# A change to a kernel

A Trainium2 kernel in raw Bass. Each change is traced through the code before it is run; then its result is given, and at the end why.

## The inputs

From the reference program:

~~~python
kernel_name = 'mk_seq_postln_d1_jaxref_r4_720aa2'
~~~

The reference program's inputs, by name, type and shape:

~~~text
L0_attn_x: float32 [8, 512, 256]
L0_attn_Wqkv: float32 [768, 256]
L0_attn_bqkv: float32 [768]
L0_attn_Wout: float32 [256, 256]
L0_attn_bout: float32 [256]
L0_attn_Wimp: float32 [1, 256]
L0_attn_bimp: float32 [1]
L0_attn_Walpha: float32 [16, 256]
L0_attn_balpha: float32 [16]
L0_attn_spike_threshold: float32 []
L0_attn_log_k: float32 [16]
L0_attn_qk_scale: float32 []
L0_ffn_ln1_g: float32 [256]
L0_ffn_ln1_b: float32 [256]
L0_ffn_ln2_g: float32 [256]
L0_ffn_ln2_b: float32 [256]
L0_ffn_Wq: float32 [256, 256]
L0_ffn_Wk: float32 [256, 256]
L0_ffn_Wv: float32 [256, 256]
L0_ffn_Wo: float32 [256, 256]
L0_ffn_Wg: float32 [256, 8]
L0_ffn_W1: float32 [8, 256, 1024]
L0_ffn_b1: float32 [8, 1024]
L0_ffn_W2: float32 [8, 1024, 256]
L0_ffn_b2: float32 [8, 256]
~~~

## The kernel

This version passes the check below. Parts that the changes do not touch are left out, as marked.

~~~python
from contextlib import ExitStack
from math import factorial, log
import concourse.bass as bass
from concourse import mybir
ALU = mybir.AluOpType
ACT = mybir.ActivationFunctionType
AX = mybir.AxisListType
F32 = mybir.dt.float32
F16 = mybir.dt.float16
BF16 = mybir.dt.bfloat16
P = 128
EPS = 1e-5
MASKED = 1e30
LOG_OFFSET = 0.92431640625
# ... lines 15 to 18 left out
LOG_FLOOR = log(LOG_GAIN * (1.0 + 1e-6 + LOG_OFFSET))
SINH = [1.0 / factorial(2 * k + 1) for k in range(8)]
def build(nc, a, out):
    x_d = a["L0_attn_x"]
    B, T, C = x_d.shape
    H = a["L0_attn_log_k"].shape[0]
    D = C // H
    E, _, F = a["L0_ffn_W1"].shape
    NT = T // P
    N = B * NT
    CH = C // P
    FC = F // P
    HPC = H // CH
    G = 4
    NG = H // G
    R3 = 3 * D
# ... lines 35 to 41 left out
    assert D == 16 and NT == 4 and T == 512 and H == 16 and C == 256 and SW == 1280
    x_t = x_d.rearrange("b (t p) c -> b p t c", p=P)
    out_t = out.rearrange("b (t p) c -> b p t c", p=P)
    ROWS = 2 * P
    SLOTS = N + E - 1
    x2_d = nc.dram_tensor("x2_scratch", [B, P, NT, C], F32, kind="Internal").ap()
    BLOCKS = 2 * SLOTS
    SCALE = 128.0
    PER_E = CH * F
    PIECE = F
    WPIECES = 2 * E * PER_E // PIECE
    wp_d = nc.dram_tensor("weight_planes", [4, P, E * PER_E], F16, kind="Internal").ap()
    xm_d = nc.dram_tensor("rows_scratch", [N, P, C], F32, kind="Internal").ap()
    yr_d = nc.dram_tensor("results_scratch", [2 * N + BLOCKS, P, C], F32, kind="Internal").ap()
    with ExitStack() as top:
        def sem(name):
            return top.enter_context(nc.semaphore(name))
        def sb(ctx, name, shape, dt=F32):
            return ctx.enter_context(nc.sbuf_tensor(name, shape, dt))
        X = sb(top, "X", [P, N, C])
        ident = sb(top, "ident", [P, P])
        identb = sb(top, "identb", [P, P], BF16)
        epsc = sb(top, "epsc", [P, 1])
        mis = top.enter_context(nc.psum_tensor("misc", [P, 512], F32))
        setup_pool = sem("setup_pool")
        passed = sem("passed")
        with ExitStack() as ctx:
            SUB = 4
# ... lines 70 to 76 stand in the diff
            SHIFT = 64.0
            KEEP = 1700
            POS = {0: (0, 0), 1: (512, 0), 3: (896, 384), 2: (1024, 0)}
            WT = sb(ctx, "WT", [P, CH, WCOL])
            WOT = sb(ctx, "WOT", [P, CH, C])
            mask = sb(ctx, "mask", [P, P], BF16)
            identh = sb(ctx, "identh", [P, P], F16)
            shiftc = sb(ctx, "shiftc", [P, P], F16)
            bias = sb(ctx, "bias", [P, WCOL])
            bout = sb(ctx, "bout", [P, C])
            thr = sb(ctx, "thr", [P, 1])
            s2 = sb(ctx, "s2", [P, 1])
            rcurv = sb(ctx, "rcurv", [P, H])
            XI = sb(ctx, "XI", [P, NT, C])
            XR = sb(ctx, "XRa", [P, NT, C])
            xT = sb(ctx, "xT", [P, CH, T])
            QK = sb(ctx, "QK", [P, NT, QKW])
            SQ = sb(ctx, "SQ", [P, NT, 2 * H, D])
            HY = SQ
            QE = XI
            AI = sb(ctx, "AI", [P, 2, NT, H + 1])
            st = sb(ctx, "st", [P, 10, NT * 2 * H])
            stat = sb(ctx, "stat", [P, NT, 5 * H])
            root = stat
            gsc = sb(ctx, "gsc", [P, 2, 2, NT, H])
            spk = sb(ctx, "spk", [P, 3, NT])
# ... lines 103 to 109 stand in the diff
            PT = sb(ctx, "PTa", [P, NPT, SW])
            DG = sb(ctx, "DG", [P, 2, NT, P], F16)
            mn = sb(ctx, "mn", [P, 2, NT])
            yT = sb(ctx, "yTa", [P, T])
            Y = sb(ctx, "Y", [P, 2, NT, C])
            YT = xT
            rin = sb(ctx, "rin", [P, NT, G])
            bst = sb(ctx, "bst", [P, NT, 6])
            mv = sb(ctx, "mv", [P, NT, 2])
            sd = sb(ctx, "sd", [P, 2, NT])
            rn = sb(ctx, "rna", [P, 2, NT])
            mP = [ctx.enter_context(nc.psum_tensor(f"mP{i}", [P, 512], F32)) for i in range(2)]
            SeP = [ctx.enter_context(nc.psum_tensor(f"SeP{i}", [P, 512], F32)) for i in range(2)]
            tP = [ctx.enter_context(nc.psum_tensor(f"tPa{i}", [P, 512], F32)) for i in range(2)]
            avP = ctx.enter_context(nc.psum_tensor("avP", [P, 512], F32))
            planes_d = nc.dram_tensor("planes_a_scratch", [2, 2, 4 * CH, P, T], F16, kind="Internal").ap()
            WL = PT[:, :, :].rearrange("p g w -> p (g w)")
            WQR = WL[:, 0:6 * C].rearrange("p (r c) -> p r c", r=6)
# ... lines 128 to 138 left out
            with nc.Block() as block:
# ... lines 140 to 145 left out
                @block.scalar
                def _(act):
                    act.dma_start(lk, a["L0_attn_log_k"].partition_broadcast(P)).then_inc(a_c_loaded, 16)
                    act.dma_start(s2[:, :], a["L0_attn_qk_scale"].partition_broadcast(P)).then_inc(a_c_loaded, 16)
                    act.dma_start(thr[:, :], a["L0_attn_spike_threshold"].partition_broadcast(P)).then_inc(a_c_loaded, 16)
                    act.dma_start(bias[:, 0:3 * C], a["L0_attn_bqkv"].partition_broadcast(P)).then_inc(a_c_loaded, 16)
                    act.dma_start(bias[:, 3 * C:3 * C + H], a["L0_attn_balpha"].partition_broadcast(P)).then_inc(a_c_loaded, 16)
                    act.dma_start(bias[:, 3 * C + H:], a["L0_attn_bimp"].partition_broadcast(P)).then_inc(a_c_loaded, 16)
                    act.dma_start(bout[:, :], a["L0_attn_bout"].partition_broadcast(P)).then_inc(a_c_loaded, 16)
                    act.wait_ge(sc_one, 1)
                    act.activation(st[:, 2, 0:H], st[:, 1, 0:H], ACT.Exp).then_inc(sc_exp, 1)
                    act.activation(sd[:, 0, 0:1], s2[:, :], ACT.Exp, scale=-1.0).then_inc(sc_exp, 1)
                    act.wait_ge(sc_one, 2)
                    act.activation(st[:, 4, 0:H], st[:, 3, 0:H], ACT.Ln).then_inc(sc_ln, 1)
                @block.gpsimd
                def _(pool):
                    pool.memset(ident[:, :], 0.0).then_inc(setup_pool, 1)
                    pool.memset(mask[:, :], 0.0).then_inc(setup_pool, 1)
# ... lines 164 to 186 stand in the diff
                        src = WQR[:, r, :] if r < 6 else WOR[:, r - 6, :]
                        if n >= 1:
                            pe.wait_ge(wt_free, n)
                        for k in range(CH):
                            mm = pe.transpose(mis[:, k * P:(k + 1) * P], src[:, k * P:(k + 1) * P], ident[:, :])
                        mm.then_inc(wt_full, 1)
                        n += 1
                    pe.wait_ge(wt_free, n)
                    for k in range(CH):
                        mm = pe.transpose(mis[:, k * 32:k * 32 + H + 1], WAR[0:H + 1, k * P:(k + 1) * P],
                                          ident[0:H + 1, 0:H + 1])
                    mm.then_inc(wt_full, 1)
                @block.vector
                def _(dve):
                    step = [0]
                    def chain(ins):
                        step[0] += 1
                        ins.then_inc(dve_a0, 1)
# ... lines 205 to 220 left out
                    for r in range(8):
                        dve.wait_ge(wt_full, r + 1)
                        dst = WT[:, :, r * P:(r + 1) * P] if r < 6 else WOT[:, :, (r - 6) * P:(r - 5) * P]
                        dve.tensor_copy(dst, mis[:, 0:C].rearrange("p (k c) -> p k c", k=CH)).then_inc(wt_free, 1)
# ... lines 225 to 244 left out
            staged = [sem(f"stage_full{i}") for i in range(STGS)]
# ... lines 246 to 251 left out
            se_full = sem("se_full")
# ... lines 253 to 257 left out
            yt_out = sem("yt_out_a")
            yr_full = sem("yr_full_a")
            yb_ready = sem("yb_ready")
            var_ready = sem("var_ready")
            sd_ready = sem("sd_ready")
            rn_ready = sem("rn_ready")
            x_ready = sem("x_ready")
            dve_a = sem("dve_a")
            PIECES = [("x", 0, -72), ("x", 1, -69), ("q", 0, -66), ("q", 1, -63), ("q", 2, -60), ("q", 3, -57), ("a", 0, -54),
                      ("k", 0, -51), ("k", 1, -48), ("e", 0, -45), ("e", 1, -42), ("v", 0, -39), ("v", 1, -36),
                      ("h", 0, -33), ("h", 1, -30), ("h", 2, -27), ("h", 3, -24), ("y", 0, 107), ("y", 1, 110),
                      ("w", 0, 113), ("w", 1, 116)]
            UNIT = {"e": 0, "k": CH, "h": 2 * CH}
            BEGIN = -84
            END = PERIOD * (B - 1) + 160
            def at_batch(n, offset):
                d = n - offset
                return d // PERIOD if d % PERIOD == 0 and 0 <= d // PERIOD < B else None
# ... lines 276 to 281 stand in the diff
                    return b
                b = at_batch(n, early)
                return b if b is not None and b + 3 >= B else None
            nth = {}
            units = {}
            for n in range(BEGIN, END):
                for kind, i, offset in PIECES:
                    b = at_batch(n, offset)
                    if b is not None:
                        nth[kind, i, b] = len(nth)
                        if kind in UNIT:
                            units[kind, i, b] = len(units)
            assert len(nth) == B * len(PIECES)
            def pieces(n, delay, kinds):
                return [(kind, i, at_batch(n - delay, offset)) for kind, i, offset in PIECES
                        if kind in kinds and at_batch(n - delay, offset) is not None]
            with nc.Block() as block:
                @block.sync
                def _(sp):
                    for n in range(BEGIN, END):
                        b = at_batch(n, -80)
                        if b is not None:
                            if b >= 1:
                                sp.wait_ge(pb_full, nth["e", 1, b - 1] + 1)
                            sp.dma_start(XI[:, :, :], x_t[b]).then_inc(x_loaded, 16)
                        b = at_batch(n, 90)
                        if b is not None:
                            if b >= 1:
                                sp.wait_ge(pb_out, nth["w", 1, b - 1] + 1)
                            sp.dma_start(XR[:, :, :], x_t[b]).then_inc(xr_loaded, 16)
# ... lines 312 to 343 stand in the diff
                        s, t = n // SUB, n % SUB
                        for kind, i, b in pieces(n, 2, "q"):
                            if i == 0 and b >= 1:
                                pool.wait_ge(pb_full, nth["h", 3, b - 1] + 1)
                            pool.wait_ge(pb_out, nth["q", i, b] + 1)
                            pool.tensor_tensor(SQ[:, i, :, :].rearrange("p h d -> p (h d)"), QK[:, i, :], QK[:, i, :],
                                               ALU.mult).then_inc(sq_ready, 1)
                        b = at_batch(n, -48)
                        if b is not None:
                            pool.wait_ge(qs_ready, b + 1)
                            if b >= 1:
                                pool.wait_ge(pb_full, nth["e", 1, b - 1] + 1)
                            for i in range(NT):
                                q3 = QK[:, i, :].rearrange("p (h d) -> p h d", d=D)
                                pool.tensor_tensor(QE[:, i, :].rearrange("p (h d) -> p h d", d=D), q3[:, 0:H, :],
                                                   st[:, 9, i * H:(i + 1) * H].unsqueeze(2).broadcast_to([P, H, D]),
                                                   ALU.mult).then_inc(qe_ready, 1)
                        for half in range(2):
                            b = at_batch(n, -39 + 2 * half)
                            if b is not None:
                                pool.wait_ge(root_ready, b + 1)
                                for i in range(2 * half, 2 * half + 2):
                                    q3 = QK[:, i, :].rearrange("p (h d) -> p h d", d=D)
                                    pool.tensor_tensor(HY[:, i, :, :], q3,
                                                       root[:, i, 0:2 * H].unsqueeze(2).broadcast_to([P, 2 * H, D]),
# ... lines 369 to 389 left out
                def _(act):
                    act.preload_act_table_set("natural_log_exp_and_others")
                    for n in range(BEGIN, END):
                        s, t = n // SUB, n % SUB
                        rooted = False
                        if t < 3 and 0 <= s < HEADS:
# ... lines 396 to 403 left out
                        if t < 3 and 0 <= h < HEADS:
                            xc = 3 * h + t
                            if t == 0 and h >= NPT:
                                act.wait_ge(av_full, (h - NPT) // G + 1)
# ... lines 408 to 411 left out
                        if t == 2 and 0 <= h < HEADS:
# ... lines 413 to 417 left out
                        if 0 <= h < HEADS:
# ... lines 419 to 425 left out
                        g = at_group(n, SUB * 10)
# ... lines 427 to 441 left out
                                    act.wait_ge(lo_ready, u - 1)
                                act.activation(QF[:, u % 2, :], mis[:, :], ACT.Copy).then_inc(pb_out, 1)
                        b = at_batch(n, -52)
                        if b is not None:
                            act.wait_ge(pb_out, nth["a", 0, b] + 1)
                            act.activation(AI[:, 1, :, :], AI[:, 0, :, :], ACT.Exp, scale=-1.0).then_inc(ea_ready, 1)
                        b = at_batch(n, -41)
                        if b is not None:
                            act.wait_ge(stat_ready, b + 1)
                            act.activation(root[:, :, :], stat[:, :, :], ACT.Sqrt).then_inc(root_ready, 1)
                            rooted = True
                        b = at_norm(n, 121, 151)
                        if b is not None:
                            act.wait_ge(var_ready, b + 1)
                            act.activation(sd[:, 0, :], mv[:, :, 1], ACT.Sqrt, bias=epsc[:, :]).then_inc(sd_ready, 1)
                            rooted = True
                        if rooted:
                            act.preload_act_table_set("natural_log_exp_and_others")
# ... lines 460 to 468 stand in the diff
                                           WT[:, k, QKW:QKW + C], start=(k == 0), stop=(k == CH - 1))
                        return mm
                    def output_rows(i, b, r):
                        for k in range(CH):
                            mm = pe.matmul(mis[:, r * C:(r + 1) * C], YT[:, k, (2 * i + r) * P:(2 * i + r + 1) * P],
                                           WOT[:, k, :], start=(k == 0), stop=(k == CH - 1))
                        return mm
                    def columns(n):
                        s, t = n // SUB, n % SUB
                        total = 0
                        if 0 <= s - 3 < HEADS:
                            total += W[NT - 1 - t] + P
                        if t < 3 and 0 <= s < HEADS:
                            total += sum(W[i] for i in REGIONS[t])
                        if t < 3 and 0 <= s - 5 < HEADS:
                            total += (T + 4 * 2 * P, T + 4 * 2 * P, 2 * P + 2 * 2 * P)[t]
                        for k in range(NT):
                            if at_group(n, SUB * 9 + k) is not None:
                                total += 4 * (T - k * P)
                        if at_group(n, SUB * 10 + 2) is not None:
                            total += NT * 2 * P
                        for kind, i, b in pieces(n, 0, "xqakevhyw"):
                            total += {"q": 4 * CH * T, "v": 4 * CH * C, "w": 4 * CH * C, "a": 8 * P}.get(kind, NT * 2 * P)
                        for kind, i, b in pieces(n, 1, "vw"):
                            total += 4 * CH * C
                        return total
                    for n in range(BEGIN, END):
                        s, t = n // SUB, n % SUB
                        h = s - 3
                        if 0 <= h < HEADS:
                            i = NT - 1 - t
                            tc = NT * h + t
                            if tc >= 2:
                                pe.wait_ge(comb_ready, tc - 1)
                            pe.matmul(SeP[tc % 2][:, 0:W[i]], op(h, 0, i * P, (i + 1) * P), op(h, 1, 0, W[i]), start=True, stop=False)
                            mm = pe.matmul(SeP[tc % 2][:, i * P:W[i]], identb[:, :], mask[:, :], start=False, stop=True)
# ... lines 505 to 512 stand in the diff
                            for i in REGIONS[t]:
                                mm = pe.matmul(mP[rc % 2][:, at:at + W[i]], op(s, 2, i * P, (i + 1) * P), op(s, 3, 0, W[i]),
                                               start=True, stop=True)
                                at += W[i]
                            mm.then_inc(m_full, 1)
                        h = s - 5
                        if t < 3 and 0 <= h < HEADS:
                            xc = 3 * h + t
                            if t == 0:
                                pe.wait_ge(dg_ready, h + 1)
                            if xc >= 2:
                                pe.wait_ge(p_ready, xc - 1)
                            first = True
                            for k in ([0], [1, 3], [2])[t]:
                                at = POS[k][1]
                                for i in range(k, NT):
                                    pe.matmul(tP[xc % 2][:, at + (i - k) * P:at + (i - k + 1) * P],
                                              YZ[:, h % NYZ, OFF[i] + k * P:OFF[i] + (k + 1) * P], ident[:, :],
                                              is_transpose=True, start=first, stop=False)
                                    first = False
                            for k in ([0], [1, 3], [2])[t]:
                                at = POS[k][1]
                                mm = pe.matmul(tP[xc % 2][:, at:at + T - k * P], shiftc[:, :],
# ... lines 536 to 538 left out
                        for k in range(NT):
                            g = at_group(n, SUB * 9 + k)
                            if g is None:
                                continue
                            b = g // NG
                            if k == 0:
                                if g >= 1:
                                    pe.wait_ge(yb_ready, g)
                                if g % NG == 0:
                                    pe.wait_ge(pb_out, nth["v", 1, b] + 1)
                                pe.wait_ge(p_ready, 3 * G * (g + 1))
                            for j in range(G):
                                at = POS[k][0]
                                mm = pe.matmul(avP[32 * j:32 * (j + 1), k * P:T], VS[:, b % 2, k, G * (g % NG) + j, :],
                                               PT[:, (G * g + j) % NPT, at:at + T - k * P], start=(k == 0), stop=(k == NT - 1))
                            if k == NT - 1:
                                mm.then_inc(av_full, 1)
                        g = at_group(n, SUB * 10 + 2)
# ... lines 557 to 561 left out
                        for kind, i, b in pieces(n, 0, "xqakevhyw"):
# ... lines 563 to 593 left out
                            elif kind == "y":
                                pe.wait_ge(yb_ready, NG * (b + 1))
# ... lines 596 to 604 left out
                        if 0 <= s < HEADS - 1:
                            spare = 3 * s + min(t + 1, 3)
                            for f in range((KEEP - columns(n)) // T):
# ... lines 608 to 612 left out
                def _(dve):
# ... lines 614 to 622 left out
                    for n in range(BEGIN, END):
                        s, t = n // SUB, n % SUB
                        h = s - 2
                        if t == 0 and 0 <= h < HEADS:
# ... lines 627 to 630 left out
                        if 0 <= h < HEADS:
# ... lines 632 to 636 left out
                            dve.wait_ge(se_full, tc + 1)
# ... lines 638 to 648 left out
                        if t == 1 and 0 <= h < HEADS:
# ... lines 650 to 652 left out
                        g = at_group(n, SUB * 10 + 3)
                        if g is not None:
                            dve.wait_ge(yr_full, g + 1)
                            b, at = g // NG, G * (g % NG) * D
                            if g % NG == 0 and b >= 2:
                                dve.wait_ge(x_ready, NT * (b - 1))
                            av = avP[:, :].rearrange("p (i j d) -> p i j d", i=NT, j=G)
                            chain(dve.reciprocal(rin[:, :, :], av[:, :, :, D]))
                            chain(dve.tensor_tensor(rin[:, :, :], rin[:, :, :],
                                                    spk[:, b % 3, :].unsqueeze(2).broadcast_to([P, NT, G]), ALU.mult))
                            dve.tensor_tensor(Y[:, b % 2, :, at:at + G * D].rearrange("p i (j d) -> p i j d", d=D),
                                              av[:, :, :, 0:D], rin[:, :, :].unsqueeze(3).broadcast_to([P, NT, G, D]),
                                              ALU.mult).then_inc(yb_ready, 1)
                        for kind, i, b in pieces(n, 1, "qa") + pieces(n, 2, "vw"):
# ... lines 667 to 675 left out
                            elif kind == "v":
                                if i == 0 and b >= 2:
                                    dve.wait_ge(av_full, NG * (b - 1))
                                for r in range(2):
                                    ins = dve.tensor_tensor(VS[:, b % 2, 2 * i + r, :, 0:D],
                                                            mis[:, r * C:(r + 1) * C].rearrange("p (h d) -> p h d", d=D),
                                                            bias[:, QKW:QKW + C].rearrange("p (h d) -> p h d", d=D), ALU.add)
# ... lines 683 to 757 left out
        with ExitStack() as ctx:
            NP = H // 2
            TP = 2 * NT
            PAIRS = B * NP
            GROUPS = B * NG
            TILES = PAIRS * TP
            LAG = 5 * TP
            AUG = R3 + 2
            SHIFT = 256.0
            RT = NT // 2
# ... lines 768 to 771 left out
            hT = sb(ctx, "hT", [P, 2, CH, T])
            QF = sb(ctx, "QF", [P, 2 * CH, T])
            HI = sb(ctx, "HIb", [P, 2 * CH, T], F16)
            LO = sb(ctx, "LOb", [P, 2 * CH, T], F16)
            STG = sb(ctx, "STGb", [P, 2, 2, NP, T], F16)
            VS = sb(ctx, "VS", [P, 2, NT, H, 32])
            PT = sb(ctx, "PT", [P, 4, 2, NT, T])
            NM = sb(ctx, "NM", [P, 2, 2 * TP])
            NMR = sb(ctx, "NMR", [2 * TP, 2, 2, P], F16)
            nmf = sb(ctx, "nmf", [2 * TP, P])
            yT = sb(ctx, "yT", [P, T])
            Y = sb(ctx, "Yb", [P, 2, NT, C])
            rin = sb(ctx, "rinb", [P, NT, G])
            YT = sb(ctx, "YTb", [P, CH, T])
# ... lines 786 to 788 left out
            WHI = X[:, 4:6, :].rearrange("p n c -> p (n c)").bitcast(F16)
            WLO = X[:, 6:8, :].rearrange("p n c -> p (n c)").bitcast(F16)
# ... lines 791 to 794 left out
            shift_d = nc.dram_tensor("shift_scratch", [2, 2, 2 * TP, P], F16, kind="Internal").ap()
            planes_d = nc.dram_tensor("planes_scratch", [2, 2, 2 * CH, P, T], F16, kind="Internal").ap()
# ... lines 797 to 799 left out
            bank = [mis, ctx.enter_context(nc.psum_tensor("bankb", [P, 512], F32))]
# ... lines 801 to 817 left out
            staged = [sem(f"staged{i}") for i in range(2)]
# ... lines 819 to 847 left out
            def at_group(n, step, t):
                d = n - slot(step, t)
                g = d // (2 * TP)
                return g if d % (2 * TP) == 0 and 0 <= g < GROUPS else None
# ... lines 852 to 854 left out
            def piece_of(k):
# ... lines 856 to 859 left out
                rows = FC // 2
                return a["L0_ffn_W2"][e].rearrange("(k p) c -> p k c", p=P)[:, rows * half:rows * (half + 1), :], 2, at
# ... lines 862 to 871 left out
            with nc.Block() as block:
                @block.sync
                def _(sp):
                    for n, name in enumerate(["Wq", "Wk", "Wv"]):
                        sp.dma_start(WQ[:, :, n * C:(n + 1) * C],
                                     a["L0_ffn_" + name].rearrange("(k p) c -> p k c", p=P)).then_inc(b_loaded, 16)
                    for n, name in enumerate(["ln1_g", "ln1_b", "ln2_g", "ln2_b"]):
# ... lines 879 to 882 left out
                    for n in range(BEGIN, END):
# ... lines 884 to 898 left out
                        g = at_group(n, 2, 7)
                        if g is not None:
                            sp.wait_ge(nmr_done, g + 1)
                            b, p0 = g // NG, 2 * (g % NG)
# ... lines 903 to 906 left out
                            for par in range(2):
                                row = 64 * par + R3
                                sp.dma_start(STG[row:row + 2, b % 2, 0, p0:p0 + 2, :],
                                             shift_d[g % 2, :, TP * par:TP * par + TP, :].rearrange("r (q i) t -> r q (i t)", q=2)).then_inc(shifted[g % 2], 16)
                        b = at_batch(n, -6, 0)
                        if b is not None:
                            if b >= 2:
                                sp.wait_ge(staged[b % 2], 192 * (b // 2))
                            sp.wait_ge(blo, 4 * b + 4)
                            sp.dma_start(planes_d[b % 2, 0].rearrange("u p t -> p u t"), HI[:, :, :]).then_inc(pl_stored, 16)
                            sp.dma_start(planes_d[b % 2, 1].rearrange("u p t -> p u t"), LO[:, :, :]).then_inc(pl_stored, 16)
                        for half in range(2):
# ... lines 919 to 922 left out
                            if b is not None:
# ... lines 924 to 929 left out
                                par = half
                                for jj, planes in [(0, (0, 0)), (1, (0, 1)), (2, (1, 0))]:
                                    for qk in range(2):
                                        src = planes_d[b % 2, planes[qk], 2 * qk:2 * qk + 2].rearrange("c (hh r d) t -> r d (c hh) t", r=2, d=D)
                                        dst = 64 * par + D * jj
                                        sp.dma_start(STG[dst:dst + D, b % 2, qk, :, :], src[par]).then_inc(staged[b % 2], 16)
# ... lines 936 to 945 left out
                def _(pool):
                    pool.memset(VS[:, :, :, :, :].rearrange("p s i h d -> p (s i h) d")[:, :, D:32], 0.0).then_inc(b_set, 1)
                    pool.wait_ge(b_set, 1)
                    pool.memset(VS[:, :, :, :, :].rearrange("p s i h d -> p (s i h) d")[:, :, D:D + 1], 1.0).then_inc(b_set, 1)
                    for n in range(BEGIN, END):
# ... lines 951 to 967 left out
                        for half in range(2):
                            b = at_batch(n, 20, 4 * half)
                            if b is not None:
                                rows = slice(RT * half, RT * (half + 1))
                                xr = X[:, NT * b + RT * half:NT * b + RT * (half + 1), :]
                                pool.wait_ge(bank_out, nth["w", half, b] + 1)
                                pool.tensor_tensor(X2[:, rows, :], X2[:, rows, :], xr, ALU.add).then_inc(x2_ready, 1)
# ... lines 975 to 977 left out
                                pool.tensor_tensor(RS[:, rows, :], X2[:, rows, :], xr, ALU.add).then_inc(rs_ready, 1)
# ... lines 979 to 986 left out
                def _(act):
                    for n in range(BEGIN, END):
# ... lines 989 to 995 left out
                        if 0 <= x < TILES:
                            p, kt, par = x // TP, x % TP // 2, x % 2
# ... lines 998 to 1000 left out
                            act.activation(PT[:, p % 4, par, kt, :], tP[x % 3][:, :], ACT.Exp).then_inc(exp_done, 1)
                        g = at_group(n, 8, 0)
# ... lines 1003 to 1015 left out
                        for kind, i, step, t in USES:
# ... lines 1017 to 1027 left out
                            elif kind == "q":
                                if b >= 1:
                                    act.wait_ge(blo, 4 * (b - 1) + i + 1)
                                act.activation(QF[:, i, :], src[:, :], ACT.Copy,
                                               scale=float(D) ** -0.5 if i < CH else 1.0).then_inc(bank_out, 1)
                            elif kind == "v":
                                if b >= 2:
                                    act.wait_ge(av_full, NG * (b - 1))
                                act.activation(VS[:, b % 2, RT * i:RT * (i + 1), :, 0:D].rearrange("p i h d -> p (i h) d"),
                                               src[:, :].rearrange("p (r d) -> p r d", d=D), ACT.Copy).then_inc(bank_out, 1)
# ... lines 1038 to 1051 left out
                def _(pe):
                    pe.wait_ge(b_set, 2)
                    def turned(dst, rows, k):
                        for i in range(NT):
                            mm = pe.transpose(dst[:, i * P:(i + 1) * P], rows(i)[:, k * P:(k + 1) * P], ident[:, :])
                        return mm
                    for n in range(BEGIN, END):
                        if 0 <= n < TILES:
                            p, i, par = n // TP, n % TP // 2, n % 2
                            b, q = p // NP, p % NP
                            if n % (NP * TP) == 0:
                                pe.wait_ge(staged[b % 2], 192 * (b // 2 + 1))
                            if n >= 2:
                                pe.wait_ge(max_done, n - 1)
                            base = 64 * par
                            pe.matmul(sP[n % 2][:, :], STG[base:base + R3, b % 2, 0, q, i * P:(i + 1) * P],
                                      STG[base:base + R3, b % 2, 1, q, :], start=True, stop=True).then_inc(s_full, 1)
                        x = n - LAG
                        if 0 <= x < TILES:
                            p, kt, par = x // TP, x % TP // 2, x % 2
# ... lines 1072 to 1077 left out
                            base = 64 * par
                            pe.matmul(tP[x % 3][:, :], STG[base:base + AUG, b % 2, 1, q, kt * P:(kt + 1) * P],
                                      STG[base:base + AUG, b % 2, 0, q, :], start=True, stop=True).then_inc(t_full, 1)
                        g = at_group(n, 2, 6)
# ... lines 1082 to 1088 left out
                        for kt in range(NT):
                            g = at_group(n, 7, 2 * kt)
                            if g is None:
                                continue
                            b = g // NG
                            if kt == 0:
# ... lines 1095 to 1097 left out
                                if g % NG == 0:
                                    pe.wait_ge(bank_out, nth["v", 1, b] + 1)
                                pe.wait_ge(exp_done, 2 * TP * (g + 1))
                            for j in range(G):
                                mm = pe.matmul(avP[32 * j:32 * (j + 1), :], VS[:, b % 2, kt, G * (g % NG) + j, :],
# ... lines 1103 to 1105 left out
                        g = at_group(n, 8, 2)
# ... lines 1107 to 1111 left out
                        for kind, i, step, t in USES:
# ... lines 1113 to 1118 left out
                            dst = bank[u % 2]
                            if kind == "h":
                                pe.wait_ge(xn1, NT * (b + 1))
                                mm = turned(dst, lambda r: XN[:, r, :], i)
                            elif kind == "q":
# ... lines 1124 to 1126 left out
                                for k in range(CH):
                                    mm = pe.matmul(dst[:, :], WQ[:, k, i * P:(i + 1) * P], hT[:, b % 2, k, :],
                                                   start=(k == 0), stop=(k == CH - 1))
                            elif kind == "v":
                                for r in range(RT):
                                    for k in range(CH):
                                        mm = pe.matmul(dst[:, r * C:(r + 1) * C], hT[:, b % 2, k, (RT * i + r) * P:(RT * i + r + 1) * P],
                                                       WQ[:, k, 2 * C:3 * C], start=(k == 0), stop=(k == CH - 1))
                            elif kind == "y":
                                pe.wait_ge(by_ready, NG * (b + 1))
                                mm = turned(dst, lambda r: Y[:, b % 2, r, :], i)
                            elif kind == "w":
                                pe.wait_ge(bank_out, nth["y", 1, b] + 1)
                                for r in range(RT):
                                    for k in range(CH):
                                        mm = pe.matmul(dst[:, r * C:(r + 1) * C], YT[:, k, (RT * i + r) * P:(RT * i + r + 1) * P],
                                                       WO[:, k, :], start=(k == 0), stop=(k == CH - 1))
                            elif kind == "m":
                                pe.wait_ge(xn2, NT * (b + 1))
                                mm = turned(dst, lambda r: X[:, NT * b + r, :], i)
                            else:
                                pe.wait_ge(bank_out, nth["m", 1, b] + 1)
                                for r in range(NT):
                                    for k in range(CH):
                                        mm = pe.matmul(dst[:, r * E:(r + 1) * E], YT[:, k, r * P:(r + 1) * P], WG[:, k, :],
# ... lines 1152 to 1154 left out
                def _(dve):
# ... lines 1156 to 1167 left out
                    for n in range(BEGIN, END):
                        if n == slot(-14, 4):
                            for par in range(2):
                                dve.memset(STG[64 * par + 32:64 * par + 64, :, 1, :, :], SHIFT).then_inc(stg_set, 1)
# ... lines 1172 to 1175 left out
                        if 0 <= n < TILES:
                            p, i, par = n // TP, n % TP // 2, n % 2
# ... lines 1178 to 1181 left out
                            col = TP * par + NT * (p % 2) + i
                            dve.tensor_reduce(NM[:, g % 2, col:col + 1], sP[n % 2][:, :], AX.X, ALU.max,
                                              negate=True).then_inc(max_done, 1)
                        g = at_group(n, 2, 7)
# ... lines 1186 to 1192 left out
                        g = at_group(n, 8, 4)
                        if g is not None:
                            dve.wait_ge(yr_full, g + 1)
                            b, at = g // NG, G * (g % NG) * D
                            if g % NG == 0 and b >= 2:
                                dve.wait_ge(bank_full, nth["y", 1, b - 2] + 1)
                            av = avP[:, :].rearrange("p (i j d) -> p i j d", i=NT, j=G)
                            chain(dve.reciprocal(rin[:, :, :], av[:, :, :, D]))
                            dve.tensor_tensor(Y[:, b % 2, :, at:at + G * D].rearrange("p i (j d) -> p i j d", d=D), av[:, :, :, 0:D],
                                              rin[:, :, :].unsqueeze(3).broadcast_to([P, NT, G, D]), ALU.mult).then_inc(by_ready, 1)
# ... lines 1203 to 1227 left out
        with ExitStack() as ctx:
# ... lines 1229 to 1233 left out
            with ExitStack() as early:
                W1H = sb(early, "W1H", [P, E * PER_E], F16)
                W1L = sb(early, "W1L", [P, E * PER_E], F16)
            Y1 = sb(ctx, "Y1", [P, N, C])
            Y2 = sb(ctx, "Y2", [P, N, C])
            W2H = sb(ctx, "W2H", [P, E * PER_E], F16)
            W2L = sb(ctx, "W2L", [P, E * PER_E], F16)
# ... lines 1241 to 1245 left out
            HH = sb(ctx, "HH", [P, 2, FC, ROWS], F16)
            HL = sb(ctx, "HL", [P, 2, FC, ROWS], F16)
# ... lines 1248 to 1258 left out
            dst = sb(ctx, "dst", [P, BLOCKS], mybir.dt.uint32)
# ... lines 1260 to 1264 left out
            XH = sb(ctx, "XH", [P, 2, CH, ROWS], F16)
            XLO = sb(ctx, "XLO", [P, 2, CH, ROWS], F16)
# ... lines 1267 to 1274 left out
            hP = [ctx.enter_context(nc.psum_tensor(f"hP{i}", [P, 512], F32)) for i in range(4)]
# ... lines 1276 to 1328 left out
            with nc.Block() as block:
                @block.sync
                def _(sp):
# ... lines 1332 to 1334 left out
                    for n, (w, loaded) in enumerate([(W1H, w1_loaded), (W1L, w1_loaded), (W2H, w2_loaded), (W2L, w2_loaded)]):
# ... lines 1336 to 1346 left out
                    for b in range(B):
                        for k, y in enumerate((Y1, Y2)):
# ... lines 1349 to 1355 left out
                def _(pool):
                    pool.memset(tri[:, :], 1.0).then_inc(cst, 1)
                    pool.memset(ones[:, :], 1.0).then_inc(cst, 1)
                    for n, (pattern, base, step) in enumerate([([[ROWS, KEYS]], 0, 0), ([[1, SLOTS]], 0, 0), ([[1, P]], 0, 0), ([[1, BLOCKS]], 0, 0),
# ... lines 1360 to 1372 left out
                    def scatter(j):
                        s = j % 2
                        pool.wait_ge(ys_ready, j + 3)
                        for h in range(2):
                            pool.indirect_dma_start(out=yr_d.rearrange("s p c -> (s p) c"),
                                                    out_offset=bass.IndirectOffsetOnAxis(ap=dst[:, 2 * j + h:2 * j + h + 1], axis=0),
# ... lines 1379 to 1441 left out
                def _(pe):
# ... lines 1443 to 1470 left out
                    def hidden(s, e, ready, free):
                        pe.wait_ge(xh_ready, ready)
                        for f in range(FC):
# ... lines 1474 to 1476 left out
                            dst = hP[b][:, (f % 2) * ROWS:(f % 2 + 1) * ROWS]
                            for k in range(CH):
                                hi = W1H[:, bass.ds(e * PER_E + (k * F + f * P), P)]
                                lo = W1L[:, bass.ds(e * PER_E + (k * F + f * P), P)]
                                pe.matmul(dst, hi, XH[:, s, k, :], start=(k == 0), stop=False)
                                pe.matmul(dst, hi, XLO[:, s, k, :], start=False, stop=False)
                                mm = pe.matmul(dst, lo, XH[:, s, k, :], start=False, stop=(k == CH - 1))
                            if f % 2 == 1:
                                mm.then_inc(h_full, 1)
                    def outputs(s, e, ready, free):
# ... lines 1487 to 1489 left out
                        for k in range(FC):
                            if k % 2 == 0:
                                pe.wait_ge(hl_ready, ready + k // 2)
                            hi = W2H[:, bass.ds(e * PER_E + k * C, C)]
                            lo = W2L[:, bass.ds(e * PER_E + k * C, C)]
                            for w, src in ((hi, HH), (hi, HL), (lo, HH)):
                                for h in range(2):
                                    mm = pe.matmul(yP[s][:, h * C:(h + 1) * C], src[:, s, k, h * P:(h + 1) * P], w,
                                                   start=False, stop=(k == FC - 1 and w is lo and h == 1))
# ... lines 1499 to 1518 left out
                def _(dve):
# ... lines 1520 to 1538 left out
                    def prefix(src, bufs, n, at):
                        d, turn = 1, 0
                        while d < n:
                            dst = bufs[turn]
                            chain(dve.tensor_copy(at(dst, 0, d), at(src, 0, d)))
                            chain(dve.tensor_tensor(at(dst, d, n), at(src, d, n), at(src, 0, n - d), ALU.add))
                            src, turn, d = dst, 1 - turn, 2 * d
                        return src
                    probs, top_p = tmp[2], [vec[3], vec[4]]
                    first = [tmp[5], tmp[6]]
                    dve.wait_ge(cst, 12)
                    for k in range(2):
# ... lines 1551 to 1554 left out
                        chain(dve.tensor_tensor(first[k], tmp[3], over_e(vec[5]), ALU.is_equal))
                        if k == 0:
                            chain(dve.scalar_tensor_tensor(tmp[1], first[0], -2.0, probs, ALU.mult, ALU.add))
                            probs = tmp[1]
                    dve.wait_ge(stored_m, 16 * B)
                    chain(dve.tensor_tensor(selb.rearrange("p (n e) -> p n e", e=E), first[0], first[1], ALU.add))
# ... lines 1561 to 1570 left out
                    tinc = prefix(ev[1], [ev[2], ev[3]], E, lambda v, lo, hi: v[:, lo:hi])
# ... lines 1572 to 1575 left out
                    for k in range(2):
                        chain(dve.tensor_tensor(tmp[3], first[k], tmp[7], ALU.mult))
# ... lines 1578 to 1619 left out
                    chain(dve.tensor_copy(dst[:, :], flat))
# ... lines 1621 to 1648 left out
                    def pair(q, first):
                        for s in range(2):
                            split_h(1 - s, 8 * q + (4 * s + 5), 2 * q + (s + 2), 10 * q + (5 * s + 8))
                            split_x(s, 2 * q + (s + 3), 8 * q + (4 * s + 12), 10 * q + (5 * s + 12))
                            result(s, 2 * q + (s + 3), None if first else 32 * q)
# ... lines 1654 to 1666 left out
                    def offset(b):
# ... lines 1668 to 1670 left out
                    for b in range(B):
# ... lines 1672 to 1681 left out
                        if b >= 1:
                            offset(b - 1)
# ... lines 1684 to 1692 left out
                    offset(B - 1)
# ... lines 1694 to 1709 left out
~~~

## The check

Each version is built for the chip and then run in the instruction-level simulator with its race detector on. The run must end, and the outputs must be finite and agree with the reference within bounds. A version can fail by a data race, a semaphore race, a deadlock, NaN or inf, wrong values, a read of memory that it has not written, or a refusal by the build. The simulator fills memory that was never written with NaN and refuses most reads of bytes that still belong to an earlier tile.

## Change 1, to the kernel above

~~~diff
--- before.py
+++ after.py
@@ -70,7 +70,8 @@
             GROUPS = B * NG
             HEADS = B * H
             PERIOD = SUB * H
-            STGS = 3
+            STGS = 4
+            LOADS = 16 * 2 * 6
             NPT = 5
             NXL = 3
             NYZ = 5
@@ -103,7 +104,8 @@
             QF = sb(ctx, "QFa", [P, 2, T])
             HI = sb(ctx, "HI", [P, 2, T], F16)
             LO = sb(ctx, "LO", [P, 2, T], F16)
-            STG = sb(ctx, "STG", [P, STGS, 4, 2, T], F16)
+            SST = sb(ctx, "SST", [P, STGS, 2, 2, T], F16)
+            SMV = sb(ctx, "SMV", [P, STGS, 2, T], F16)
             VS = sb(ctx, "VSa", [P, 2, NT, H, 32])
             XL = sb(ctx, "XL", [P, NXL, SW])
             YZ = sb(ctx, "YZ", [P, NYZ, SW])
@@ -164,23 +166,23 @@
                     pool.memset(epsc[:, :], EPS).then_inc(setup_pool, 1)
                     pool.memset(shiftc[:, :], -SHIFT).then_inc(setup_pool, 1)
                     pool.memset(VS[:, :, :, :, :].rearrange("p s i h d -> p (s i h d)"), 0.0).then_inc(setup_pool, 1)
-                    pool.wait_ge(setup_pool, 5)
+                    pool.memset(SST[:, :, :, :, :].rearrange("p g o r t -> p (g o r t)").bitcast(F32), 0.0).then_inc(setup_pool, 1)
+                    pool.memset(SMV[:, :, 0, :], 0.0).then_inc(setup_pool, 1)
+                    pool.memset(SMV[:, :, 1, :], -LOG_OFFSET).then_inc(setup_pool, 1)
+                    pool.wait_ge(setup_pool, 8)
                     for par in range(2):
-                        pool.memset(STG[64 * par + 32:64 * par + 64, :, 2, :, :], 1.0).then_inc(setup_pool, 1)
-                        pool.wait_ge(setup_pool, 6 + 2 * par)
-                        pool.memset(STG[64 * par + 32:64 * par + 64, :, 3, :, :], -LOG_OFFSET).then_inc(setup_pool, 1)
-                        pool.wait_ge(setup_pool, 7 + 2 * par)
+                        pool.memset(SST[64 * par + 32:64 * par + 64, :, 1, par, :], 1.0 / 16).then_inc(setup_pool, 1)
                     pool.memset(VS[:, :, :, :, :].rearrange("p s i h d -> p (s i h) d")[:, :, D:D + 1], 1.0).then_inc(setup_pool, 1)
                     pool.affine_select(out=ident[:, :], in_=ident[:, :], compare_op=ALU.not_equal, fill=1.0,
                                        base=0, pattern=[[-1, P]], channel_multiplier=1).then_inc(setup_pool, 1)
                     pool.affine_select(out=mask[:, :], in_=mask[:, :], compare_op=ALU.is_ge, fill=MASKED,
                                        base=0, pattern=[[-1, P]], channel_multiplier=1).then_inc(setup_pool, 1)
-                    pool.wait_ge(setup_pool, 12)
+                    pool.wait_ge(setup_pool, 13)
                     pool.tensor_copy(identb[:, :], ident[:, :]).then_inc(setup_pool, 1)
                     pool.tensor_scalar(identh[:, :], ident[:, :], 1.0 / SHIFT, 0.0, ALU.mult, ALU.add).then_inc(setup_pool, 1)
                 @block.tensor
                 def _(pe):
-                    pe.wait_ge(setup_pool, 14)
+                    pe.wait_ge(setup_pool, 15)
                     pe.wait_ge(a_w_loaded, 64)
                     n = 0
                     for r in range(8):
@@ -276,6 +278,9 @@
             def at_group(n, offset):
                 d = n - offset
                 return d // (SUB * G) if d % (SUB * G) == 0 and 0 <= d // (SUB * G) < GROUPS else None
+            def at_pair(n, offset):
+                d = n - offset
+                return d // (2 * SUB) if d % (2 * SUB) == 0 and 0 <= d // (2 * SUB) < HEADS // 2 else None
             def at_norm(n, early, late):
                 b = at_batch(n, late)
                 if b is not None and b + 3 < B:
@@ -312,32 +317,27 @@
                         for kind, i, b in pieces(n, 3, "keh"):
                             u = units[kind, i, b]
                             if kind == "k" and i == 0 and b >= 2:
-                                for g in range(NG * (b - 2), NG * (b - 1)):
-                                    sp.wait_ge(staged[g % STGS], 320 * (g // STGS + 1))
+                                for pr in range(H // 2 * (b - 1) - STGS, H // 2 * (b - 1)):
+                                    sp.wait_ge(staged[pr % STGS], LOADS * (pr // STGS + 1))
                             sp.wait_ge(lo_ready, u + 1)
                             row = UNIT[kind] + i
                             sp.dma_start(planes_d[b % 2, 0, row], HI[:, u % 2, :]).then_inc(pl_stored[u % 2], 16)
                             sp.dma_start(planes_d[b % 2, 1, row], LO[:, u % 2, :]).then_inc(pl_stored[u % 2], 16)
-                        g = at_group(n, -16)
-                        if g is not None:
-                            b, gg = g // NG, g % NG
-                            if gg == 0:
+                        pr = at_pair(n, -12)
+                        if pr is not None:
+                            b, pp = pr // (H // 2), pr % (H // 2)
+                            if pp == 0:
                                 for i in range(2):
                                     sp.wait_ge(pl_stored[i], 32 * 2 * CH * (b + 1))
-                            if g >= STGS:
-                                sp.wait_ge(se_full, G * NT * (g - STGS + 1))
-                            rows = planes_d[b % 2].rearrange("l (o c) (q s r d) t -> l c q s r d o t", c=CH, q=2, s=2, r=2)
-                            for s in range(2):
-                                for par in range(2):
-                                    dst = 64 * par
-                                    hi, lo = rows[0, gg // 2, gg % 2, s, par], rows[1, gg // 2, gg % 2, s, par]
-                                    sp.dma_start(STG[dst:dst + D, g % STGS, :, s, :], hi).then_inc(staged[g % STGS], 16)
-                                    for qk in range(2):
-                                        first, second = (hi, lo) if qk == 0 else (lo, hi)
-                                        sp.dma_start(STG[dst + D:dst + 2 * D, g % STGS, qk:4:2, s, :],
-                                                     first[:, qk:4:2]).then_inc(staged[g % STGS], 16)
-                                        sp.dma_start(STG[dst + 2 * D:dst + 3 * D, g % STGS, qk:4:2, s, :],
-                                                     second[:, qk:4:2]).then_inc(staged[g % STGS], 16)
+                            if pr >= STGS:
+                                sp.wait_ge(se_full, 2 * NT * (pr - STGS + 1))
+                            rows = planes_d[b % 2].rearrange("l (o c) (s r d) t -> l c s r d o t", c=CH, s=NG, r=2)
+                            for par in range(2):
+                                hi, lo = rows[0, pp // NG, pp % NG, par], rows[1, pp // NG, pp % NG, par]
+                                for jj, (still, moving) in enumerate([(hi, hi), (hi, lo), (lo, hi)]):
+                                    dst = 64 * par + D * jj
+                                    sp.dma_start(SST[dst:dst + D, pr % STGS, :, par, :], still[:, 0:4:2]).then_inc(staged[pr % STGS], 16)
+                                    sp.dma_start(SMV[dst:dst + D, pr % STGS, :, :], moving[:, 1:4:2]).then_inc(staged[pr % STGS], 16)
                 @block.gpsimd
                 def _(pool):
                     for n in range(BEGIN, END):
@@ -460,9 +460,9 @@
                 @block.tensor
                 def _(pe):
                     def op(h, o, lo, hi):
-                        j = h % G
-                        depth = R3 + 1 if o >= 2 else R3
-                        return STG[64 * (j % 2):64 * (j % 2) + depth, (h // G) % STGS, o, j // 2, lo:hi]
+                        if o % 2 == 0:
+                            return SST[:, (h // 2) % STGS, o // 2, h % 2, lo:hi]
+                        return SMV[:, (h // 2) % STGS, o // 2, lo:hi]
                     def value_rows(i, b, r):
                         for k in range(CH):
                             mm = pe.matmul(mis[:, r * C:(r + 1) * C], xT[:, k, (2 * i + r) * P:(2 * i + r + 1) * P],
@@ -505,8 +505,8 @@
                             mm.then_inc(se_full, 1)
                         if t < 3 and 0 <= s < HEADS:
                             rc = 3 * s + t
-                            if t == 0 and s % G == 0:
-                                pe.wait_ge(staged[(s // G) % STGS], 320 * (s // G // STGS + 1))
+                            if t == 0 and s % 2 == 0:
+                                pe.wait_ge(staged[(s // 2) % STGS], LOADS * (s // 2 // STGS + 1))
                             if rc >= 2:
                                 pe.wait_ge(ln_ready, rc - 1)
                             at = 0
~~~

### Trace

1. The hunks in order.
- Hunk 1: `STGS` goes from 3 to 4 (four `staged` semaphores); new `LOADS` = 192.
- Hunk 2: `STG` is replaced by `SST` [128,4,2,2,512] and `SMV` [128,4,2,512], both F16.
- Hunk 3: new Pool memsets of `SST` and `SMV`; the `setup_pool` waits become 8, 13, 15; the waits inside the `par` loop are removed.
- Hunk 4: new helper `at_pair`.
- Hunk 5: SP stages per head pair, 12 DMAs each; the waits on `staged` and `se_full` are rewritten.
- Hunk 6: `op` returns all 128 partitions of `SST` or `SMV`.
- Hunk 7: PE waits on `staged` once per pair.

2. Space. `STG` took 3·4·2·512·2 = 24576 bytes per partition. `SST` takes 4·2·2·512·2 = 16384 and `SMV` 4·2·512·2 = 8192, together 24576. The SBUF total is unchanged, and one semaphore is added.

3. `setup_pool` counts.
- Before `pool.wait_ge(setup_pool, 8)`: ident, mask, epsc, shiftc, VS, SST, SMV[0], SMV[1], which is 8 increments.
- After it: two `SST` memsets (10), VS ones (11), two `affine_select` (13), matching `wait_ge(setup_pool, 13)`.
- Then identb and identh give 15, matching `pe.wait_ge(setup_pool, 15)`.

Each wait equals the total of everything issued before it, so no other set of increments can meet it. Do the five instructions between the waits overlap? They write `SST` rows 32–63 at par 0, `SST` rows 96–127 at par 1, `VS`, `ident` and `mask`, all disjoint. Their overlap with the zero memset of `SST` is ordered by the wait for 8, which is needed because the Trainium skill, GPSIMD Engine Reference, says consecutive Pool instructions are no barrier between cores. The removed loop waits separated only memsets that no longer exist.

4. Legality of the memsets. The `bitcast(F32)` view is the whole contiguous tensor: 8192 halves, 4096 words per partition. The partial memsets start at partitions 32 and 96 and cover 32 partitions each. `SMV[:, :, 0, :]` is a [128,4,512] pattern in SBUF, which Pool can write.

5. Is every byte read by the 128-partition matmul written first? The memsets cover all of `SST` and both halves of `SMV`. The DMAs then overwrite rows 64·par..64·par+47: in `SST` only at index `par`, in `SMV` for both `par`. The staging DMAs sit in the later block; PE starts only after `setup_pool` ≥ 15, and the first staging DMA follows `pl_stored`, `lo_ready` and the PE pieces behind them. No unwritten byte is read.

6. Score matmul (o=0 against o=1), head h with par = h%2.
- Stationary `SST[:, slot, 0, par]` holds DMA data on 48 rows and zero on the other 80, since the 1/16 memset touches only index `1` of the o axis.
- Moving `SMV[:, slot, 0]` holds this head's 48 rows, the partner head's 48 finite rows, and zeros.
- The products are hi·hi, hi·lo, lo·hi from `[(hi, hi), (hi, lo), (lo, hi)]`. The old code gave o=0 the blocks hi, hi, lo and o=1 the blocks hi, lo, hi. The sums are the same, and the partner rows meet zeros.

7. Hyperbolic matmul (o=2 against o=3). The old depth `R3 + 1` added one row of 1.0 × (−LOG_OFFSET). Now, for par 0, the stationary has data on rows 0–47, 1/16 on rows 48–63 (rows 32–47 of the memset are overwritten by the DMA with jj=2) and zero on 64–127. The moving has −LOG_OFFSET on rows 48–63. Sixteen rows × (1/16) × (−LOG_OFFSET) give −LOG_OFFSET. The constant 0.92431640625 equals 1893/2048, exact in fp16, and 1/16 is a power of two, so each term is exact in fp32. For par 1 rows 112–127 do the same, while rows 48–63 of `SST[..., 1, 1]` stay zero. Only summation order can differ, at fp32 rounding size.

8. Source indexing. `"l (o c) (s r d) t -> l c s r d o t"` with c=2, s=NG=4, r=2 gives d=16, o=4. The head is 8c+2s+r. With pp = pr%8, `rows[0, pp // NG, pp % NG, par]` gives head 8(pp//4)+2(pp%4)+par = 2pp+par. `op` reads slot (h//2)%4 at index h%2, which agrees. `still[:, 0:4:2]` is [16,2,512] for o=0,2 into `SST[dst:dst + D, slot, :, par, :]`, also [16,2,512], read back at `o // 2`. `moving[:, 1:4:2]` carries o=1,3 likewise. Both sides are F16, so SP needs no cast.

9. `staged` counts. Each pair issues 2·3·2 = 12 DMAs × 16 = 192 = `LOADS`. Pair pr is issued at n = 8pr−12, and PE waits at n = 8pr (s=2pr, t=0) for 192(pr//4+1): pair 0 needs 192 on slot 0, pair 3 needs 192 on slot 3, pair 4 needs 384 on slot 0, pair 9 needs 576 on slot 1. Can pair pr+4's increments fill pair pr's count? The Trainium skill, DMA: Bandwidth & Descriptors, warns of exactly this for shared semaphores. Pair pr+4 is issued only after `se_full` ≥ 8(pr+1), raised by PE matmuls that come after the wait for pair pr. Only pair pr's DMAs can meet that wait.

10. Slot reuse. Readers of pair pr−4 are the `mP` matmuls of heads 2pr−8 and 2pr−7 (n up to 8pr−26) and the `SeP` matmuls with h = s−3 (head 2pr−7 at n = 8pr−16..8pr−13). `se_full` rises once per tc = 4h+t, so 8(pr−3) is reached at tc = 4(2pr−7)+3, the last reader. For pr=4: value 8, tc=7, n=19, and SP issues at n=20. The Trainium skill, TensorE: Matmul & The Clock Gate, states that matmuls complete in program order, so the earlier `mP` reads have finished too. The wait is `sp.wait_ge(se_full, 2 * NT * (pr - STGS + 1))`, and it holds for the last pair by the same formula.

11. Deadlock? The awaited increment lies at n = 8pr−13, before SP's n = 8pr−12. For pp=0 the pair is issued at n = 64b−12. The last plane store ("h",3) is at 64b−24+3 = 64b−21, earlier in SP's order. Eight units per batch alternate on u%2, four each × 32 = 128 = `32 * 2 * CH`. The wait is satisfiable.

12. Overwrite of `planes_d[b % 2]`. For b=2 the first store ("k",0, n = 128−51+3 = 80) waits on pairs 4..7: `staged[0..3]` ≥ 384. These cumulative values include pairs 0..3. Could a later pair disturb them? By n=80 SP has issued pairs up to 11 (n=76). Pair 8 was issued only after `se_full` ≥ 40, which implies pair 4 had fully landed, and pairs 9, 10, 11 likewise follow pairs 5, 6, 7. Every batch-0 read of the plane is therefore complete before the store, and 384 is a whole-pair value.

13. The filler matmuls under `(KEEP - columns(n)) // T` (lines 608–612) are left out, so their operands cannot be checked here.

14. No fault was found in counts, indices or values. The riskiest new access is the staging DMA into a reused `SST`/`SMV` slot, now read across all 128 partitions by both heads of a pair; `sp.wait_ge(se_full, 2 * NT * (pr - STGS + 1))` closes it at the exact last reader. The next risk is the offset spread over sixteen rows, which step 7 shows to be exact. The version should pass.

Verdict before the run: it passes the check (chance of passing: 88 in 100).

### Result

The version failed with a data race.

~~~text
RaceCondition: Serialization hazard (Pool instruction with Q7 core 0 writing SBUF partitions 32-47 then Pool instruction with Q7 core 2 writing SBUF partitions 32-47): the earlier instruction is Pool instruction #13 and engine Pool is only synchronized with Pool instructions through #12 when the current instruction issues; two Q7 cores both reading, or both writing, the same 16 SBUF partitions at the same time can corrupt data and hang the Pool engine (seen on trn2 hardware). Make the Pool engine wait for the earlier instruction's completion before it issues the current one.
Earlier instruction:
I-81 :  PL Memset wait:S[setup_pool]>=8 out=[dt.float16@SST_set+263168:[[8192, 32], [2048, 4], [1, 512]]] mode=Const constant=11264  update:S[setup_pool]++1
Current instruction:
I-83 :  PL Memset out=[dt.float32@VSa_set+16:[[4096, 128], [32, 128]]] mode=Const constant=1065353216  update:S[setup_pool]++1
~~~

## Trying a fix

The message names I-81, the par 0 memset of `SST[64 * par + 32:64 * par + 64, :, 1, par, :]`, as the earlier Pool instruction and I-83, the `VS` ones memset, as the current one. Cores are counted from the operand's start partition: I-81 starts at 32, so core 0 writes 32-47; I-83 starts at 0, so core 2 writes them. Disjoint bytes do not help. The last wait, for 8, covers neither `SST` memset. Change 1 set this off by removing the waits inside the `par` loop. The par 1 memset conflicts likewise: its cores 0 and 1 write 96-127, which belong to cores 6 and 7 in `VS`. Both must complete before `VS`. Eight plus two increments give 10, so one wait after the loop suffices; the two memsets share no partitions.

~~~diff
--- before.py
+++ after.py
@@ -173,4 +173,5 @@
                     for par in range(2):
                         pool.memset(SST[64 * par + 32:64 * par + 64, :, 1, par, :], 1.0 / 16).then_inc(setup_pool, 1)
+                    pool.wait_ge(setup_pool, 10)
                     pool.memset(VS[:, :, :, :, :].rearrange("p s i h d -> p (s i h) d")[:, :, D:D + 1], 1.0).then_inc(setup_pool, 1)
                     pool.affine_select(out=ident[:, :], in_=ident[:, :], compare_op=ALU.not_equal, fill=1.0,
~~~

The wait for 10 completes both `SST` memsets before the `VS` memset and the two `affine_select` instructions, all of which start at partition 0. Exactly ten increments precede it, so it can be met, and the totals 13 and 15 stay. No space is added. What remains is a later fault hidden by this one, in the pair staging or in the filler matmuls that are left out; the printed counts and indices agree, so passing is likely. Chance of passing: 89 in 100.

The patched version passed the check.

The run confirms that one wait for 10 after the loop removes the reported pair and that nothing further fails the check. The patch cures the fault: both partial memsets complete before `VS` is written. It gives up only their overlap with the `VS` memset and the two `affine_select` instructions. All of the staging change stays, and the printed code shows no other place to mend.

## Why change 1 failed

The deciding rule comes from the message: two Q7 cores must not both write, or both read, the same 16 partitions at once, even in different tensors. Before the change, `pool.wait_ge(setup_pool, 7 + 2 * par)`, at par 1 a wait for 9, held back the `VS` memset. The message reports corruption and hangs seen on trn2; no chip run of this kernel is shown.

The trace in hindsight. Step 3 visited the place and closed it wrongly. It asked "Do the five instructions between the waits overlap?" and answered "all disjoint", assuming that only shared bytes need ordering on Pool. Its last sentence, "The removed loop waits separated only memsets that no longer exist", is false: the last removed wait, at par 1, stood between a 32-partition memset and the surviving `VS` memset. The diff shows this, and the passing code's wait after every partial-partition memset was the sign.

Step 4 noted the starts at 32 and 96 but tested only legality. Step 14's "The version should pass", and its choice of the staging DMA as the riskiest new access, followed from step 3. The staging arguments of steps 9, 10 and 12 hold, and the patched version leaves those lines as they were.

To carry over. When a change removes or merges waits between Pool compute instructions, or adds such an instruction, list what each removed wait held back and count the Q7 cores of each operand from its start partition. Where two instructions would have different cores both write, or both read, the same 16 partitions, check that the earlier one has completed before the later one issues, even if the tensors differ.
